# A change to a kernel

A Trainium2 kernel in raw Bass. Each change is traced through the code before it is run; then its result is given, and at the end why.

## The inputs

From the reference program:

~~~python
kernel_name = 'mk_dlrm_tower_d1_rec_r8_42eb0e'
~~~

The reference program's inputs, by name, type and shape:

~~~text
dense_ctx: float32 [512, 16]
ids: int32 [512, 39]
tbl_0: float32 [125000, 16]
tbl_1: float32 [12500, 16]
tbl_2: float32 [1250, 16]
tbl_3: float32 [1000, 16]
tbl_4: float32 [1250, 16]
tbl_5: float32 [1000, 16]
tbl_6: float32 [125000, 16]
tbl_7: float32 [1250, 16]
tbl_8: float32 [1250, 16]
tbl_9: float32 [125000, 16]
tbl_10: float32 [125000, 16]
tbl_11: float32 [12500, 16]
tbl_12: float32 [1250, 16]
tbl_13: float32 [125000, 16]
tbl_14: float32 [1000, 16]
tbl_15: float32 [125000, 16]
tbl_16: float32 [1250, 16]
tbl_17: float32 [1000, 16]
tbl_18: float32 [1250, 16]
tbl_19: float32 [1250, 16]
tbl_20: float32 [1000, 16]
tbl_21: float32 [1250, 16]
tbl_22: float32 [1000, 16]
tbl_23: float32 [125000, 16]
tbl_24: float32 [125000, 16]
tbl_25: float32 [1250, 16]
tbl_26: float32 [1250, 16]
tbl_27: float32 [125000, 16]
tbl_28: float32 [1000, 16]
tbl_29: float32 [125000, 16]
tbl_30: float32 [1250, 16]
tbl_31: float32 [1000, 16]
tbl_32: float32 [1250, 16]
tbl_33: float32 [1000, 16]
tbl_34: float32 [1250, 16]
tbl_35: float32 [125000, 16]
tbl_36: float32 [125000, 16]
tbl_37: float32 [1250, 16]
tbl_38: float32 [1250, 16]
W_top1: float32 [272, 512]
b_top1: float32 [512]
W_top2: float32 [512, 256]
b_top2: float32 [256]
W_top3: float32 [256, 1]
L0_rec_W0: float32 [1, 1521, 128]
L0_rec_W1: float32 [1, 4992, 128]
~~~

## The kernel

This version passes the check below. Parts that the changes do not touch are left out, as marked.

~~~python
from contextlib import ExitStack
import concourse.bass as bass
from concourse import mybir
F32 = mybir.dt.float32
BF16 = mybir.dt.bfloat16
F16 = mybir.dt.float16
F32R = mybir.dt.float32r
I32 = mybir.dt.int32
U8 = mybir.dt.uint8
ACT = mybir.ActivationFunctionType
ALU = mybir.AluOpType
B, M, D = 512, 39, 16
H = 128
CH = 128
NCH = B // CH
BB = 32
NB = CH // BB
GB = 8
NG = BB // GB
COLS = BB * D
P3 = 3 * M
PAIRS = M * (M + 1) // 2
NT = -(-PAIRS // 128)
FULL = NT - 1
LEFT = PAIRS - 128 * FULL
ROWS = [128] * FULL + [96]
DVE_ROUNDS = (1, 3, 5)
ACT_TO = [n - sum(m < n for m in DVE_ROUNDS) for n in range(NT + 1)]
DVE_TO = [n - ACT_TO[n] for n in range(NT + 1)]
LAG = 2
LAG1 = 4
CUTS = (0, 32, 39)
SEAMS = (1,)
SPLIT_AT = (4, 6)
TURNS = ((0, 5), (5, 11), (11, 16))
G_AT = 4
G_KEPT = 2
XT_AT = 4
SPREAD_AT = 5
MO = M + 1
QB = GB // 2
QC = MO * QB
HALF = D * QB
XBUFS = 3
K = NCH * NB
TILES = NT * K
RING = 4
RING2 = 8
HOT = 5
LATER = 4
DENSE, F1, F2 = 16, 512, 256
M1, M2 = F1 // 128, F2 // 128
SP = 125
VOCAB = [125000, 12500, 1250, 1000, 1250, 1000, 125000, 1250, 1250, 125000, 125000, 12500, 1250, 125000, 1000, 125000,
         1250, 1000, 1250, 1250, 1000, 1250, 1000, 125000, 125000, 1250, 1250, 125000, 1000, 125000, 1250, 1000, 1250,
         1000, 1250, 125000, 125000, 1250, 1250]
ORDER = [f for v in (1250, 1000) for f in range(M) if VOCAB[f] == v] + [f for f in range(M) if VOCAB[f] > 1250]
SETS = [(0, 8, 10), (8, 8, 10), (16, 9, 8)]
PAIRS_OF = [rows // 2 for _, _, rows in SETS]
E = 3 * 16
NS = 25
PARTS = (0, 3, 2, 2)
LATE_AT = (NT + 1, 2 * NT + 3)
IDS_HELD = 24
LOOK_AT = 4
SLOTS = LATER * sum(PARTS)
HEAD_SLOTS = 16
PIECES = ((0, 16), (16, NS), (NS, M))
ACT_FIELDS = 5
def build_tower(nc, ids, tables, pair_w_a, pair_w_b, touches, select, w1, w_top1, w_dense, w_top2, b_top2, w_top3,
                dense_t, ident_b, ident_f, own_row, ident_h, row_ids, small_tables, y):
    with ExitStack() as ctx:
        def sb(name, shape, dt=F32):
            return ctx.enter_context(nc.sbuf_tensor(name, shape, dt))
        def bank(name):
            return ctx.enter_context(nc.psum_tensor(name, [128, 512], F32))
        def sem(name):
            return ctx.enter_context(nc.semaphore(name))
        ids_sb = sb("ids_sb", [128, NCH * M], I32)
        pair_w_hi = sb("pair_w_hi", [128, NT, H], F32R)
        pair_w_lo = sb("pair_w_lo", [128, FULL, H], F32R)
        sel = sb("sel", [P3, NT, 128], BF16)
        odd = sb("odd", [128, NCH, NS], I32)
        later_ids = sb("later_ids", [SP, IDS_HELD, CH], F16)
        row_id = sb("row_id", [SP, len(SETS), max(PAIRS_OF)])
        tab_parts0 = sb("tab_parts0", [SP, 8, 10, 3, D], BF16)
        tab_parts1 = sb("tab_parts1", [SP, 8, 10, 3, D], BF16)
        half_h = sb("half_h", [128, NCH, NS], F16)
        eye_h = sb("eye_h", [128, 128], F16)
        later_hot = sb("later_hot", [SP, HOT, LATER, CH], BF16)
        later_low = sb("later_low", [128, LATER * max(PARTS) * D], I32)
        wt1 = sb("wt1", [128, 2, F1])
        wtd = sb("wtd", [128, F1])
        wt2 = sb("wt2", [128, M1, F2])
        bt2 = sb("bt2", [128, M2])
        wt3 = sb("wt3", [128, M2])
        dense_sb = sb("dense_sb", [128, B])
        dense_h1 = sb("dense_h1", [128, M1, B - CH])
        idb = sb("idb", [128, 128], BF16)
        idf = sb("idf", [128, 128])
        emb = sb("emb", [128, NCH * M * D])
        rest = sb("rest", [128, M * D])
        later_looked = rest[:, 0:LATER * max(PARTS) * E].rearrange("b (f q d) -> b f q d", q=3, d=D)
        parts = sb("parts", [128, D, 3, M], BF16)
        x3 = sb("x3", [P3, 2, NB * NG * 2, D, QB], BF16)
        own = sb("own", [128, QB])
        xblk = sb("xblk", [128, XBUFS, NG, QB, MO])
        with ExitStack() as early:
            def sb_early(name, shape, dt=F32):
                return early.enter_context(nc.sbuf_tensor(name, shape, dt))
            wa = sb_early("wa", [128, NT, H])
            wb = sb_early("wb", [128, NT, H])
            touch = sb_early("touch", [128, NT, M])
            half_i = sb_early("half_i", [128, NCH, NS], I32)
            looked = sb_early("looked", [128, NS, 3, D])
            low_word = sb_early("low_word", [128, NS * D], I32)
            tab = [sb_early(f"tab{n}", [SP, w, rows, D]) for n, (_, w, rows) in enumerate(SETS)]
            tab_parts = [tab_parts0, tab_parts1, sb_early("tab_parts2", [SP, *SETS[2][1:], 3, D], BF16)]
            onehot = [sb_early(f"onehot{n}", [SP, PAIRS_OF[n], SETS[n][1], CH], BF16) for n in range(len(SETS))]
            pair_w = sb_early("pair_w", [128, NT, H])
        prod = sb("prod", [128, RING, COLS])
        prod_hi = sb("prod_hi", [128, RING2, COLS], F32R)
        prod_lo = sb("prod_lo", [128, RING2, COLS], F32R)
        g_sb = sb("g_sb", [128, 2, MO, CH])
        x1h = sb("x1h", [H, COLS])
        x1_t = sb("x1_t", [128, NG * H])
        z2 = emb[:, 0:CH]
        h1 = emb[:, CH:CH + F1].rearrange("p (m b) -> p m b", m=M1)
        y_sb = emb[0:1, CH + F1:CH + F1 + B]
        h2 = dense_sb[:, 0:M2 * CH].rearrange("p (m b) -> p m b", m=M2)
        w1_sb = sb("w1_sb", [128, M, H])
        pair_bank = [bank("pair_bank0"), bank("pair_bank1")]
        turn_bank = bank("turn_bank")
        x1_banks = [bank("x1_bank0"), bank("x1_bank1")]
        g_bank = [bank("g_bank0"), bank("g_bank1")]
        misc_bank = bank("misc_bank")
        h1_banks = ([turn_bank] * M1, [pair_bank[0], pair_bank[1], x1_banks[1], misc_bank])
        h2_banks = ([turn_bank] * M2, [turn_bank, g_bank[0]])
        y_bank = (turn_bank, g_bank[1])
        dense_bank = [g_bank[0], g_bank[1], x1_banks[1], turn_bank]
        id_bank = [turn_bank, x1_banks[0], g_bank[1], misc_bank]
        later_id_bank = [g_bank[0], x1_banks[1]]
        look_bank = [(pair_bank[0], pair_bank[1]), (g_bank[0], turn_bank), (x1_banks[0], g_bank[1])]
        ids_in = sem("ids_in")
        pair_w_in = sem("pair_w_in")
        row_id_in = sem("row_id_in")
        eye_in = sem("eye_in")
        ids_halved = sem("ids_halved")
        half_ok = sem("half_ok")
        odd_ok = sem("odd_ok")
        id_spread = sem("id_spread")
        tab_in = [sem(f"tab_in{n}") for n in range(len(SETS))]
        tab_hi = sem("tab_hi")
        tab_low = sem("tab_low")
        tab_low_rest = sem("tab_low_rest")
        onehot_done = sem("onehot_done")
        looked_up = sem("looked_up")
        looked_ok = sem("looked_ok")
        picked = sem("picked")
        low_ok = sem("low_ok")
        words_done = sem("words_done")
        small_in = sem("small_in")
        w1_in = sem("w1_in")
        idf_in = sem("idf_in")
        mlp_in = sem("mlp_in")
        dense_in = sem("dense_in")
        dense_mm = sem("dense_mm")
        dense_dve = sem("dense_dve")
        dense_act = sem("dense_act")
        h1_sum = sem("h1_sum")
        gathered = [[sem(f"gathered{c}_{p}") for p in range(len(SPLIT_AT) if c else 1)] for c in range(NCH)]
        split_first_done = sem("split_first_done")
        split_left = sem("split_left")
        split_mid = sem("split_mid")
        split_done = sem("split_done")
        turned = sem("turned")
        x3_a = sem("x3_a")
        x3_b = sem("x3_b")
        pair_sel = sem("pair_sel")
        sq_done = sem("sq_done")
        hi_act = sem("hi_act")
        hi_dve = sem("hi_dve")
        lo_done = sem("lo_done")
        pair_w_sum = sem("pair_w_sum")
        touched = sem("touched")
        pair_w_done = sem("pair_w_done")
        pair_w_split = sem("pair_w_split")
        own_in = sem("own_in")
        xt_done = sem("xt_done")
        xblk_ones = sem("xblk_ones")
        xblk_done = sem("xblk_done")
        l1_done = sem("l1_done")
        later_spread = sem("later_spread")
        later_ids_ok = sem("later_ids_ok")
        later_hot_done = sem("later_hot_done")
        later_row = sem("later_row")
        x1_kept = sem("x1_kept")
        x1_turned = sem("x1_turned")
        x1_done = sem("x1_done")
        g_mm = sem("g_mm")
        g_act = sem("g_act")
        g_dve = sem("g_dve")
        z2_mm = sem("z2_mm")
        z2_done = sem("z2_done")
        h1_mm = sem("h1_mm")
        h1_done = sem("h1_done")
        h2_mm = sem("h2_mm")
        h2_done = sem("h2_done")
        y_mm = sem("y_mm")
        y_kept = sem("y_kept")
        y_out = sem("y_out")
        def wait(eng, s, value):
            if value > 0:
                eng.wait_ge(s, value)
        def upper(ap):
            return ap.bitcast(BF16).rearrange("p (n two) -> p n two", two=2)[:, :, 1]
        def by_d(ap):
            return ap.rearrange("p (i d) -> p d i", d=D)
        def low_bytes(ap):
            return ap.rearrange("p f r d -> p (f r d)").bitcast(U8).rearrange(
                "p (n d four) -> p n four d", d=D, four=4)[:, :, 0:2, :]
        def pieces(c):
            return len(PIECES) + c * len(SPLIT_AT)
        def wait_whole(eng, c, f1):
            if c == 0 or PARTS[c]:
                eng.wait_ge(words_done, lookups(c) if c or f1 == M else sum(f + w <= f1 for f, w, _ in SETS))
            if c:
                for p in range(len(SPLIT_AT)):
                    if CUTS[p + 1] <= f1:
                        eng.wait_ge(gathered[c][p], 16 * (CUTS[p + 1] - max(CUTS[p], first_gathered(c))))
            elif f1 == M:
                eng.wait_ge(gathered[0][0], gathers(0))
        def piece(c, f1):
            return pieces(c - 1) + CUTS.index(f1) if c else [end for _, end in PIECES].index(f1) + 1
        def piece_of(c, f):
            return [f < end for end in CUTS[1:]].index(True) if c else 0
        def rows_before(n):
            return sum(PAIRS_OF[:n])
        def halved(bank):
            return bank[0:SP, :].bitcast(F16)
        def bank_fields(n):
            w = SETS[n][1]
            m = -(-w // 2)
            return (look_bank[n][0], 0, m), (look_bank[n][1], m, w - m)
        def looked_rows(bank, fields, row):
            return bank[:, 0:fields * 2 * E].rearrange("b (f r e) -> b f r e", r=2, e=E)[:, :, row, :]
        def nth(c, part):
            return sum(PARTS[:c]) + part
        def picks(c, part):
            return len(SETS) + nth(c, part) + 1
        def first_gathered(c):
            return LATER * PARTS[c] if c else NS
        def look_step(c, part):
            return ((c - 1) * NB + part + (c > 1 and PARTS[c] < 3)) * NT + LOOK_AT
        def look_at(n):
            return [(c, part) for c in range(1, NCH) for part in range(PARTS[c]) if look_step(c, part) == n]
        def looks_ahead_of(n):
            return sum(look_step(c, part) < n for c in range(1, NCH) for part in range(PARTS[c]))
        def hot_at(n):
            return [(c, part, r) for c in range(1, NCH) for part in range(PARTS[c]) for r in range(HOT)
                    if max(look_step(c, part) - 6 + r, (c - 1) * NB * NT) == n]
        def later_cols(f):
            return g_bank[f // 2][:, f % 2 * 2 * E:(f % 2 + 1) * 2 * E]
        def later_rows(half, row):
            return looked_rows(g_bank[half], 2, row)
        def turned_x1(k):
            return x1_banks[0 if k == K - 1 else k % 2]
        def lookups(c):
            return len(SETS) + sum(parts > 0 for parts in PARTS[:c + 1])
        def gathers(c):
            return 16 * (M - first_gathered(c))
        def turn_banks(c):
            return (x1_banks[0], misc_bank, pair_bank[0]) if c else (turn_bank, misc_bank, pair_bank[0])
        def turned_x(c, part):
            d0, d1 = TURNS[part]
            return (x3[:, c % 2, :, d0:d1, :].rearrange("p g d b -> p d g b"),
                    turn_banks(c)[part][0:P3, 0:(d1 - d0) * CH // 2].bitcast(BF16).rearrange(
                        "p (d g b) -> p d g b", g=NB * NG * 2, b=QB))
        def ended(k):
            return (k + 1) % NB == 0 and (k + 1) // NB in SEAMS
        def block_rows(k):
            return x3[:, k // NB % 2, k % NB * NG * 2:(k % NB + 1) * NG * 2, :, :].rearrange("p g d b -> p (g d b)")
        def hi(n):
            return prod_hi[0:ROWS[n % NT], n % RING2, :]
        def lo(n):
            return prod_lo[:, n % RING2, :] if n % NT < FULL else prod_hi[32:64, n % RING2, :]
        def g_cols(k, pair, half):
            b0 = (k % NB) * BB + pair * 2 * GB
            return g_sb[:, k // NB % 2, :, b0:b0 + 2 * GB].rearrange("p i (g h b) -> p i g h b", g=2, b=QB)[:, :, :, half, :]
        def g_out(k, pair, half):
            if k == K - 1 and pair == 1:
                return (turned_x1(k) if half else misc_bank)[:, 0:2 * QC]
            if pair == 1 and not ended(k):
                return x1_banks[k % 2][:, 0:2 * QC] if half else misc_bank[:, QC:3 * QC]
            return g_bank[half][:, 0:2 * QC]
        def g_bank_cols(k, pair, half):
            return g_out(k, pair, half).rearrange("p (g b i) -> p i g b", g=2, b=QB)
        def x1_halves(k):
            return (slice(0, COLS // 2), slice(COLS // 2, COLS)) if k == K - 1 else (slice(0, COLS),)
        block = ctx.enter_context(nc.Block())
        @block.sync
        def _(sp):
            sp.dma_start(ids_sb[:, :], ids).then_inc(ids_in, 16)
            sp.dma_start(eye_h[:, :], ident_h).then_inc(eye_in, 16)
            sp.dma_start(row_id[:, :, :], row_ids).then_inc(row_id_in, 16)
            sp.dma_start(own[:, :], own_row).then_inc(own_in, 16)
            for n, (f0, w, rows) in enumerate(SETS):
                for at in (slice(0, 112), slice(112, SP)):
                    sp.dma_start(tab[n][at, :, :, :], small_tables[n][at]).then_inc(tab_in[n], 16)
            sp.dma_start(idb[:, :], ident_b).then_inc(small_in, 16)
            sp.wait_ge(onehot_done, PAIRS_OF[0])
            sp.dma_start(wa[:, :, :], pair_w_a).then_inc(pair_w_in, 16)
            sp.dma_start(wb[:, :, :], pair_w_b).then_inc(pair_w_in, 16)
            sp.dma_start(touch[:, :, :], touches).then_inc(pair_w_in, 16)
            sp.dma_start(sel[:, :, :], select).then_inc(small_in, 16)
            sp.dma_start(wtd[:, :], w_dense).then_inc(dense_in, 16)
            sp.dma_start(dense_sb[:, :], dense_t).then_inc(dense_in, 16)
            sp.wait_ge(gathered[0][0], gathers(0))
            sp.dma_start(idf[:, :], ident_f).then_inc(idf_in, 16)
            for k in range(3):
                sp.wait_ge(xblk_done, k + 1)
                if k == 0:
                    sp.wait_ge(touched, 1)
                    sp.wait_ge(looked_up, len(SETS))
                    sp.wait_ge(pair_w_sum, 1)
                    sp.dma_start(w1_sb[:, :, :], w1.rearrange("(i j) h -> j i h", i=M)).then_inc(w1_in, 16)
                if k == 1:
                    sp.dma_start(wt1[:, :, :], w_top1.rearrange("(k p) n -> p k n", p=128)).then_inc(mlp_in, 16)
                if k == 2:
                    sp.dma_start(wt2[:, :, :], w_top2.rearrange("(k p) n -> p k n", p=128)).then_inc(mlp_in, 16)
                    sp.dma_start(bt2[:, :], b_top2).then_inc(mlp_in, 16)
                    sp.dma_start(wt3[:, :], w_top3).then_inc(mlp_in, 16)
            sp.wait_ge(y_kept, NCH)
            sp.dma_start(y, y_sb[:, :]).then_inc(y_out, 16)
            sp.wait_ge(y_out, 16)
        @block.gpsimd
        def _(pool):
            pool.wait_ge(ids_in, 16)
            for c in range(NCH):
                for f in range(first_gathered(c), M):
                    at = (c * M + f) * D
                    pool.indirect_dma_start(
                        out=emb[:, at:at + D], out_offset=None, in_=tables[f],
                        in_offset=bass.IndirectOffsetOnAxis(ap=ids_sb[:, c * M + f:c * M + f + 1], axis=0),
                    ).then_inc(gathered[c][piece_of(c, f)], 16)
        @block.tensor
        def _(pe):
            def turn(c, part):
                pe.wait_ge(split_first_done, pieces(c))
                pe.wait_ge(split_mid, pieces(c))
                pe.wait_ge(split_done, pieces(c))
                kept = 2 * (c * NB - (1 if c in SEAMS else 2))
                if c and part == 0:
                    pe.wait_ge(g_dve, kept)
                if c and part == 1:
                    pe.wait_ge(g_act, kept)
                d0, d1 = TURNS[part]
                out = turn_banks(c)[part][0:P3, :].bitcast(BF16).rearrange("p (d b) -> p d b", b=CH)
                for d in range(d0, d1):
                    mm = pe.transpose(out[:, d - d0, :], parts[:, d, :, :].rearrange("b q i -> b (q i)"), idb[:, :])
                mm.then_inc(turned, 1)
            def select_pair(n):
                k, t = divmod(n, NT)
                if n % (NT * NB) == 0:
                    pe.wait_ge(x3_a, 2 * (k // NB + 1))
                    pe.wait_ge(x3_b, k // NB + 1)
                wait(pe, sq_done, n - 1)
                pe.matmul(pair_bank[n % 2][0:ROWS[t], :], sel[:, t, 0:ROWS[t]], block_rows(k),
                          start=True, stop=True).then_inc(pair_sel, 1)
            def turn_x(k):
                wait(pe, xblk_done, k)
                pe.wait_ge(x3_b, k // NB + 1)
                wait(pe, g_act, 2 * (k - 1))
                for g in range(NG):
                    mm = pe.matmul(misc_bank[:, g * MO:g * MO + M], block_rows(k)[:, g * H:(g + 1) * H],
                                   sel[:, 0, 0:M], start=True, stop=True)
                mm.then_inc(xt_done, 1)
            def layer1(n):
                k, t = divmod(n, NT)
                pe.wait_ge(lo_done, n + 1)
                if t == 0:
                    wait(pe, x1_done, k - 1)
                    wait(pe, g_dve, 2 * (k - 1))
                    if k == 1:
                        pe.wait_ge(dense_act, 2)
                p = slice(0, ROWS[t])
                mm = pe.matmul(x1_banks[k % 2][:, :], pair_w_hi[p, t, :], hi(n), start=(t == 0), stop=(t == FULL))
                if t < FULL:
                    pe.matmul(x1_banks[k % 2][:, :], pair_w_hi[p, t, :], lo(n), start=False, stop=False)
                    mm = pe.matmul(x1_banks[k % 2][:, :], pair_w_lo[p, t, :], hi(n), start=False, stop=False)
                mm.then_inc(l1_done, 1)
            def turn_x1(k):
                pe.wait_ge(x1_kept, k + 1)
                if k == K - 1:
                    pe.wait_ge(g_dve, 2 * k)
                for g in range(NG):
                    if k == K - 1 and g == NG // 2:
                        pe.wait_ge(x1_kept, K + 1)
                    mm = pe.transpose(turned_x1(k)[:, g * H:(g + 1) * H], x1h[:, g * 128:(g + 1) * 128], idf[:, :])
                mm.then_inc(x1_turned, 1)
            def contract_d(k, pair):
                if k == 0 and pair == 0:
                    pe.wait_ge(dense_dve, 2)
                if pair == 0:
                    pe.wait_ge(x1_done, k + 1)
                    pe.wait_ge(xblk_done, k + 1 if ended(k) else min(k + 2, K))
                    pe.wait_ge(picked, len(SETS) + looks_ahead_of((k + 2) * NT))
                    wait(pe, g_act, 2 * k)
                    wait(pe, g_dve, 2 * k)
                elif k == K - 1:
                    pe.wait_ge(x1_done, K + 1)
                elif ended(k):
                    pe.wait_ge(g_act, 2 * k + 1)
                    pe.wait_ge(g_dve, 2 * k + 1)
                for at in range(2):
                    g = 2 * pair + at
                    for half in range(2):
                        rows = slice(half * HALF, (half + 1) * HALF)
                        mm = pe.matmul(g_out(k, pair, half)[:, at * QC:(at + 1) * QC], x1_t[rows, g * H:(g + 1) * H],
                                       xblk[rows, k % XBUFS, g, :, :].rearrange("p b i -> p (b i)"), start=True, stop=True)
                mm.then_inc(g_mm, 1)
            def look_up_later(c, part):
                pe.wait_ge(picked, len(SETS) + nth(c, part))
                pe.wait_ge(dense_dve, 2)
                k = look_step(c, part) // NT
                kept = 2 * k if k and ended(k - 1) else 2 * (k - 1)
                wait(pe, g_act, kept)
                wait(pe, g_dve, kept)
                for r in range(HOT):
                    pe.wait_ge(later_hot_done, HOT * nth(c, part) + r + 1)
                    for f in range(LATER):
                        rows = tab_parts[part // 2][:, LATER * (part % 2) + f, 2 * r:2 * r + 2, :, :]
                        mm = pe.matmul(later_cols(f), later_hot[:, r, f, :],
                                       rows.rearrange("p r q d -> p (r q d)"), start=(r == 0 and f % 2 == 0),
                                       stop=(r == HOT - 1 and f % 2 == 1))
                    mm.then_inc(later_row, 1)
            def spread_later(q, bank):
                for s in range(8 * q, min(8 * q + 8, SLOTS)):
                    c = [s < LATER * sum(PARTS[:n + 1]) for n in range(NCH)].index(True)
                    f = s - LATER * sum(PARTS[:c])
                    mm = pe.transpose(halved(bank)[:, s % 8 * CH:(s % 8 + 1) * CH],
                                      half_h[:, c, f:f + 1].to_broadcast([128, SP]), eye_h[:, :])
                mm.then_inc(later_spread, 1)
            def layer2(c, i0, i1):
                if i0 == 0:
                    pe.wait_ge(g_act, 2 * NB * (c + 1))
                    pe.wait_ge(g_dve, 2 * NB * (c + 1))
                    wait(pe, y_kept, c)
                for i in range(i0, i1):
                    mm = pe.matmul(turn_bank[:, 0:CH], w1_sb[:, i, :], g_sb[:, c % 2, i, :], start=(i == 0), stop=(i == M - 1))
                if i1 == M:
                    mm.then_inc(z2_mm, 1)
            def columns(banks, m):
                return banks[m][:, m * CH:(m + 1) * CH]
            def h1_part(c, m, part, last=False):
                cols = slice(m * 128, (m + 1) * 128)
                w, rows = ((wtd[:, cols], dense_sb[:, c * CH:(c + 1) * CH]), (wt1[:, 0, cols], g_sb[:, c % 2, M, :]),
                           (wt1[:, 1, cols], z2[:, :]))[part]
                return pe.matmul(columns(h1_banks[last], m), w, rows, start=(part == (not last)), stop=(part == 2))
            def dense_part(m):
                pe.matmul(dense_bank[m][:, 0:B - CH], wtd[:, m * 128:(m + 1) * 128], dense_sb[:, 0:B - CH], start=True,
                          stop=True).then_inc(dense_mm, 1)
            def mlp1(c):
                pe.wait_ge(z2_done, c + 1)
                for m in range(M1):
                    for part in (1, 2):
                        mm = h1_part(c, m, part)
                    mm.then_inc(h1_mm, 1)
            def last_mlp1():
                for m in range(M1):
                    h1_part(NCH - 1, m, 1, True)
                pe.wait_ge(z2_done, NCH)
                for m in range(M1):
                    h1_part(NCH - 1, m, 2, True).then_inc(h1_mm, 1)
            def mlp2(c, last=False):
                if not last:
                    pe.wait_ge(h1_done, M1 * (c + 1))
                for m in range(M2):
                    for q in range(M1):
                        if last and m == 0:
                            pe.wait_ge(h1_done, M1 * c + q + 1)
                        mm = pe.matmul(columns(h2_banks[last], m), wt2[:, q, m * 128:(m + 1) * 128], h1[:, q, :],
                                       start=(q == 0), stop=(q == M1 - 1))
                    mm.then_inc(h2_mm, 1)
            def mlp3(c, last=False):
                if not last:
                    pe.wait_ge(h2_done, M2 * (c + 1))
                for q in range(M2):
                    if last:
                        pe.wait_ge(h2_done, M2 * c + q + 1)
                    mm = pe.matmul(y_bank[last][0:1, 0:CH], wt3[:, q:q + 1], h2[:, q, :], start=(q == 0),
                                   stop=(q == M2 - 1))
                mm.then_inc(y_mm, 1)
            def seam(c):
                n, k = c * NB * NT, c * NB
                for m in range(n - LAG1, n):
                    layer1(m)
                    if m % NT == G_AT:
                        contract_d(k - 2, 0)
                        contract_d(k - 2, 1)
                turn_x1(k - 1)
                contract_d(k - 1, 0)
                turn(c, 0)
                pe.wait_ge(xblk_done, k)
                turn(c, 1)
                pe.wait_ge(sq_done, n - 1)
                turn(c, 2)
                contract_d(k - 1, 1)
                select_pair(n)
                select_pair(n + 1)
                layer2(c - 1, 0, 4)
                select_pair(n + 2)
                layer2(c - 1, 4, 8)
                select_pair(n + 3)
                layer2(c - 1, 8, 13)
            def step(n):
                c, j, t = n // (NT * NB), n // NT % NB, n % NT
                m = n - LAG1
                k, u = divmod(m, NT)
                if c in SEAMS and j == 0 and t < LAG1:
                    if t == 0:
                        seam(c)
                    return
                late = 1 <= c < NCH and j == 0
                if late and t == 0:
                    layer1(m)
                    layer1(m + 1)
                    pe.wait_ge(x1_done, n // NT - 1)
                    turn(c, 0)
                    pe.wait_ge(xblk_done, n // NT)
                    turn(c, 1)
                    pe.wait_ge(sq_done, n - 1)
                    turn(c, 2)
                    layer1(m + 2)
                if n < TILES:
                    select_pair(n)
                if m >= 0 and (not late or t >= LAG1):
                    layer1(m)
                if late and t == 1:
                    layer1(m + 2)
                if t == XT_AT and n < TILES:
                    turn_x(n // NT)
                for part in look_at(n):
                    look_up_later(*part)
                if u == 0 and k >= 1 and not ended(k - 1):
                    turn_x1(k - 1)
                if u == G_AT and k >= 1 and not ended(k - 1):
                    contract_d(k - 1, 0)
                    contract_d(k - 1, 1)
                if n >= TILES:
                    return
                if n in LATE_AT:
                    pe.wait_ge(dense_act, 2)
                    pe.wait_ge(later_ids_ok, HEAD_SLOTS // 8 + LATE_AT.index(n))
                    spread_later(HEAD_SLOTS // 8 + LATE_AT.index(n), turn_bank)
                if c in SEAMS and 13 + 3 * (NT * j + t - LAG1) < M:
                    layer2(c - 1, 13 + 3 * (NT * j + t - LAG1), min(16 + 3 * (NT * j + t - LAG1), M))
                if j == 2 and c >= 1 and c not in SEAMS:
                    layer2(c - 1, 3 * t, 3 * t + 3)
                if j == 3 and c >= 1 and t < 6 and c not in SEAMS:
                    layer2(c - 1, 21 + 3 * t, 24 + 3 * t)
                if j == 0 and c >= 2 and t == 2:
                    mlp1(c - 2)
                if j == 0 and c >= 2 and t == 6:
                    mlp2(c - 2)
                if j == 1 and c >= 2 and t == 3:
                    mlp3(c - 2)
            pe.wait_ge(eye_in, 16)
            pe.wait_ge(half_ok, 1)
            for f in range(NS):
                mm = pe.transpose(halved(id_bank[f // 8])[:, f % 8 * CH:(f % 8 + 1) * CH],
                                  half_h[:, 0, f:f + 1].to_broadcast([128, SP]), eye_h[:, :])
                if f % 8 == 7 or f == NS - 1:
                    mm.then_inc(id_spread, 1)
                if f == 7:
                    for q in range(HEAD_SLOTS // 8):
                        spread_later(q, later_id_bank[q])
            for n in range(len(SETS)):
                pe.wait_ge(tab_hi, n + 1)
                pe.wait_ge(tab_low, n + 1)
                if n == 1:
                    pe.wait_ge(later_ids_ok, 1)
                if n == 2:
                    pe.wait_ge(tab_low_rest, 1)
                    pe.wait_ge(onehot_done, rows_before(3))
                for r in range(PAIRS_OF[n]):
                    pe.wait_ge(onehot_done, rows_before(n) + r + 1)
                    for bank, first, fields in bank_fields(n):
                        for f in range(fields):
                            rows = tab_parts[n][:, first + f, 2 * r:2 * r + 2, :, :]
                            mm = pe.matmul(bank[:, f * 2 * E:(f + 1) * 2 * E], onehot[n][:, r, first + f, :],
                                           rows.rearrange("p r q d -> p (r q d)"), start=(r == 0 and f == 0),
# ... lines 593 to 601 left out
            pe.wait_ge(small_in, 32)
            pe.wait_ge(picked, len(SETS))
            pe.wait_ge(dense_in, 32)
            dense_part(0)
            dense_part(1)
            for part in range(len(TURNS)):
                turn(0, part)
            step(0)
# ... lines 610 to 642 left out
        def _(dve):
            def split_rest(c, f0=0, f1=M):
                fields = slice(f0 * D, f1 * D)
                wait_whole(dve, c, f1)
                wait(dve, split_mid, pieces(c - 1) if c else 0)
                x = emb[:, c * M * D + f0 * D:c * M * D + f1 * D]
                dve.tensor_tensor(rest[:, fields], x, upper(x), ALU.subtract).then_inc(split_left, 1)
            def split_lo(c, f0=0, f1=M):
                fields = slice(f0 * D, f1 * D)
                dve.wait_ge(split_left, piece(c, f1))
                wait(dve, turned, len(TURNS) * c)
                dve.tensor_tensor(parts[:, :, 2, f0:f1], by_d(rest[:, fields]), by_d(upper(rest[:, fields])),
                                  ALU.subtract).then_inc(split_done, 1)
            def halve_ids():
                dve.wait_ge(ids_in, 16)
                small = ids_sb[:, :].rearrange("b (c f) -> b c f", c=NCH)[:, :, 0:NS]
                dve.tensor_scalar(half_i[:, :, :], small, 1, None, ALU.logical_shift_right).then_inc(ids_halved, 1)
                dve.wait_ge(ids_halved, 1)
                dve.tensor_copy(half_h[:, :, :], half_i[:, :, :]).then_inc(half_ok, 1)
                dve.tensor_scalar(odd[:, :, :], small, 1, None, ALU.bitwise_and).then_inc(odd_ok, 1)
            def one_hot(n):
                w = SETS[n][1]
                dve.wait_ge(id_spread, n + 1 if w == 8 else n + 2)
                for r in range(PAIRS_OF[n]):
                    for f0 in range(0, w, 8):
                        f1 = min(f0 + 8, w)
                        last = dve.tensor_scalar(onehot[n][:, r, f0:f1, :].rearrange("p w b -> p (w b)"),
                                                 halved(id_bank[n + f0 // 8])[:, 0:(f1 - f0) * CH], row_id[:, n, r:r + 1],
                                                 None, ALU.is_equal)
                    last.then_inc(onehot_done, 1)
            def keep_low_rest():
                dve.wait_ge(tab_in[2], 32)
                dve.tensor_copy(tab_parts[2][:, ACT_FIELDS:, :, 1:3, :].rearrange("p f r q d -> p (f r) q d"),
                                low_bytes(tab[2][:, ACT_FIELDS:, :, :])).then_inc(tab_low_rest, 1)
            def pick(n):
                dve.wait_ge(odd_ok, 1)
                dve.wait_ge(looked_ok, n + 1)
                for bank, first, fields in bank_fields(n):
                    f0 = SETS[n][0] + first
                    last = dve.copy_predicated(looked[:, f0:f0 + fields, :, :].rearrange("b f q d -> b f (q d)"),
                                               odd[:, 0, f0:f0 + fields].unsqueeze(2).to_broadcast([128, fields, E]),
                                               looked_rows(bank, fields, 1))
                last.then_inc(picked, 1)
            def pick_later(c, part):
                dve.wait_ge(looked_ok, picks(c, part))
                for half in range(2):
                    f0 = LATER * part + 2 * half
                    last = dve.copy_predicated(later_looked[:, f0:f0 + 2, :, :].rearrange("b f q d -> b f (q d)"),
                                               odd[:, c, f0:f0 + 2].unsqueeze(2).to_broadcast([128, 2, E]),
                                               later_rows(half, 1))
                last.then_inc(picked, 1)
            def words(n, c=0):
                f0, w = (0, LATER * PARTS[c]) if c else SETS[n][:2]
                done = lookups(c) if c else n + 1
                dve.wait_ge(picked, picks(c, PARTS[c] - 1) if c else n + 1)
                low, words_in = (later_low[:, 0:w * D], later_looked[:, 0:w, :, :]) if c else (
                    low_word[:, f0 * D:(f0 + w) * D], looked[:, f0:f0 + w, :, :])
                dve.scalar_tensor_tensor(low.rearrange("b (f d) -> b f d", d=D), words_in[:, :, 2, :], 256.0,
# ... lines 701 to 706 left out
            def keep_turned(c):
                for part in (0, 2):
                    dve.wait_ge(turned, len(TURNS) * c + part + 1)
                    dve.tensor_copy(*turned_x(c, part)).then_inc(x3_a, 1)
            def later_one_hot(c, part, r):
                at = HOT * nth(c, part) + r
                dve.wait_ge(later_ids_ok, LATER * nth(c, part) // 8 + 1)
                s = LATER * nth(c, part) % IDS_HELD
                wait(dve, later_row, at + 1 - HOT)
                dve.tensor_scalar(later_hot[:, r, :, :].rearrange("p w b -> p (w b)"),
                                  later_ids[:, s:s + LATER, :].rearrange("p w b -> p (w b)"),
                                  row_id[:, 0, r:r + 1], None, ALU.is_equal).then_inc(later_hot_done, 1)
            def round_hi(n):
                k, t = divmod(n, NT)
                dve.wait_ge(sq_done, n + 1)
                wait(dve, l1_done, n + 1 - RING2)
                dve.tensor_copy(hi(n), prod[0:ROWS[t], n % RING, :]).then_inc(hi_dve, 1)
            def take_lo(n):
                k, t = divmod(n, NT)
                if t in DVE_ROUNDS:
                    dve.wait_ge(hi_dve, len(DVE_ROUNDS) * k + DVE_TO[t + 1])
                else:
                    dve.wait_ge(hi_act, (NT - len(DVE_ROUNDS)) * k + ACT_TO[t + 1])
                wait(dve, l1_done, n + 1 - RING2)
                rows = slice(0, 128) if t < FULL else slice(32, 64)
                dve.tensor_tensor(lo(n), prod[rows, n % RING, :], prod_hi[rows, n % RING2, :],
                                  ALU.subtract).then_inc(lo_done, 1)
            def tile(n):
                if n < TILES + 1 and (n - 1) % NT in DVE_ROUNDS:
                    round_hi(n - 1)
                if LAG <= n < TILES + LAG and not (n % (NT * NB) == 0 and NT * NB <= n < TILES or n % (NT * NB) == 1 and NT * NB <= n < TILES):
                    take_lo(n - LAG)
            def spread_x(k):
                dve.wait_ge(xt_done, k + 1)
                wait(dve, g_mm, 2 * (k - XBUFS + 1))
                x_turned = misc_bank[:, 0:NG * MO].rearrange("p (g i) -> p g i", g=NG)[:, :, 0:M]
                dve.tensor_tensor(xblk[:, k % XBUFS, :, :, 0:M], x_turned.unsqueeze(2).to_broadcast([128, NG, QB, M]),
                                  own[:, :].unsqueeze(1).unsqueeze(3).to_broadcast([128, NG, QB, M]),
                                  ALU.mult).then_inc(xblk_done, 1)
            def keep_g(k, pair):
                dve.wait_ge(g_mm, 2 * k + pair + 1)
                dve.tensor_copy(g_cols(k, pair, 1), g_bank_cols(k, pair, 1)).then_inc(g_dve, 1)
# ... lines 749 to 762 left out
            def step(n):
                c, j, t = n // (NT * NB), n // NT % NB, n % NT
                k = n // NT
                splits = j == 3 and c + 1 < NCH
                looks = PARTS[c + 1] if c + 1 < NCH else 0
                seam = c in SEAMS and j == 0
                if c >= 1 and j == 0 and t == 0:
                    keep_turned(c)
                    if seam:
                        keep_g(k - 1, 1)
                    else:
                        take_lo(n - 1)
                tile(n)
                for part in look_at(n - 1):
                    pick_later(*part)
                if t == G_KEPT and k >= 2 and not ended(k - 1) and not ended(k - 2):
                    keep_g(k - 2, 0)
                    keep_g(k - 2, 1)
# ... lines 781 to 786 left out
                if look_at(n - 2) and look_at(n - 2)[0][1] == looks - 1:
                    words(0, c + 1)
                for p in range(len(SPLIT_AT) - 1):
                    if splits and t == SPLIT_AT[p]:
                        split_rest(c + 1, CUTS[p], CUTS[p + 1])
# ... lines 792 to 803 left out
            def keep_dense(m):
                dve.wait_ge(dense_mm, m + 1)
                dve.tensor_copy(dense_h1[:, m, :], dense_bank[m][:, 0:B - CH]).then_inc(dense_dve, 1)
            halve_ids()
            dve.wait_ge(row_id_in, 16)
            for n in range(len(SETS)):
                one_hot(n)
            dve.wait_ge(own_in, 16)
# ... lines 812 to 853 left out
        def _(act):
            def keep_turned(c):
                act.wait_ge(turned, len(TURNS) * c + 2)
                act.activation(*turned_x(c, 1), ACT.Copy).then_inc(x3_b, 1)
            def split_first(c, f0=0, f1=M):
                wait_whole(act, c, f1)
                wait(act, turned, len(TURNS) * c)
                act.activation(parts[:, :, 0, f0:f1],
                               by_d(upper(emb[:, c * M * D + f0 * D:c * M * D + f1 * D])), ACT.Copy).then_inc(split_first_done, 1)
            def split_second(c, f0=0, f1=M):
                act.wait_ge(split_left, piece(c, f1))
                wait(act, turned, len(TURNS) * c)
                act.activation(parts[:, :, 1, f0:f1],
                               by_d(upper(rest[:, f0 * D:f1 * D])), ACT.Copy).then_inc(split_mid, 1)
            def square(n):
                t = n % NT
                act.wait_ge(pair_sel, n + 1)
                wait(act, lo_done, n + 1 - RING)
                act.activation(prod[0:ROWS[t], n % RING, :], pair_bank[n % 2][0:ROWS[t], :], ACT.Square).then_inc(sq_done, 1)
            def round_hi(n):
                act.wait_ge(sq_done, n + 1)
                wait(act, l1_done, n + 1 - RING2)
                act.activation(hi(n), prod[0:ROWS[n % NT], n % RING, :], ACT.Copy).then_inc(hi_act, 1)
            def tile(n):
                if n == 1:
                    round_hi(0)
                if n < TILES:
                    square(n)
                if n >= 2 and (n - 1) % NT not in DVE_ROUNDS and not (n % (NT * NB) == 0 and n < TILES):
                    round_hi(n - 1)
            def keep_x1h(k):
                act.wait_ge(l1_done, NT * (k + 1))
                wait(act, x1_turned, k)
                for cols in x1_halves(k):
                    act.activation(x1h[:, cols], x1_banks[k % 2][:, cols], ACT.Copy).then_inc(x1_kept, 1)
            def keep_x1(k):
                act.wait_ge(x1_turned, k + 1)
                wait(act, g_mm, 2 * k)
                for cols in x1_halves(k):
                    act.activation(x1_t[:, cols], turned_x1(k)[:, cols], ACT.Copy).then_inc(x1_done, 1)
            def keep_g(k, pair):
                act.wait_ge(g_mm, 2 * k + pair + 1)
                act.activation(g_cols(k, pair, 0), g_bank_cols(k, pair, 0), ACT.Copy).then_inc(g_act, 1)
            def keep_z2(c):
                act.wait_ge(z2_mm, c + 1)
                act.activation(z2[:, :], turn_bank[:, 0:CH], ACT.Copy).then_inc(z2_done, 1)
            def relu2(c, last=False):
                for m in range(M2):
                    act.wait_ge(h2_mm, M2 * c + (m + 1 if last else M2))
                    act.activation(h2[:, m, :], h2_banks[last][m][:, m * CH:(m + 1) * CH], ACT.Relu,
                                   bias=bt2[:, m:m + 1]).then_inc(h2_done, 1)
            def keep_y(c, last=False):
                act.wait_ge(y_mm, c + 1)
                act.activation(y_sb[:, c * CH:(c + 1) * CH], y_bank[last][0:1, 0:CH], ACT.Copy).then_inc(y_kept, 1)
            def keep_later_ids(q, bank):
                act.wait_ge(later_spread, q + 1)
                s0, s1 = 8 * q, min(8 * q + 8, SLOTS)
                if s1 > IDS_HELD:
                    act.wait_ge(later_hot_done, HOT * PARTS[1])
                    s0, s1 = s0 - IDS_HELD, s1 - IDS_HELD
                act.activation(later_ids[:, s0:s1, :].rearrange("p w b -> p (w b)"), halved(bank)[:, 0:(s1 - s0) * CH],
                               ACT.Copy).then_inc(later_ids_ok, 1)
            def step(n):
# ... lines 917 to 925 left out
                for part in look_at(n - 1):
                    keep_looked_later(*part)
                if t == 3 and k >= 1 and not ended(k - 1):
                    square(n)
                    keep_x1h(k - 1)
                    round_hi(n - 1)
                else:
                    tile(n)
                if t == G_KEPT and k >= 2 and not ended(k - 1) and not ended(k - 2):
                    keep_g(k - 2, 0)
                    keep_g(k - 2, 1)
                if t == 5 and k >= 1 and not ended(k - 1):
                    keep_x1(k - 1)
                if t == 1 and j == 1 and c >= 2:
                    relu2(c - 2)
                if t == 4 and j == 1 and c >= 2:
                    keep_y(c - 2)
                if n - 1 in LATE_AT:
                    keep_later_ids(HEAD_SLOTS // 8 + LATE_AT.index(n - 1), turn_bank)
                for p in range(len(SPLIT_AT) - 1):
                    if splits and t == SPLIT_AT[p]:
                        split_first(c + 1, CUTS[p], CUTS[p + 1])
                    if splits and t == SPLIT_AT[p] + 1:
                        split_second(c + 1, CUTS[p], CUTS[p + 1])
                if splits and t == NT - 1:
# ... lines 951 to 958 left out
                    if c + 1 in SEAMS:
                        keep_g(k, 0)
                    else:
                        round_hi(n)
            def keep_dense(m):
                act.wait_ge(dense_mm, m + 1)
                act.activation(dense_h1[:, m, :], dense_bank[m][:, 0:B - CH], ACT.Copy).then_inc(dense_act, 1)
            def keep_table(n):
                act.wait_ge(tab_in[n], 32)
                f, r = SETS[n][1:]
                act.activation(tab_parts[n][:, :, :, 0, :].rearrange("p f r d -> p (f r) d"),
                               upper(tab[n][:, :, :, :].rearrange("p f r d -> p (f r d)")).rearrange("p (n d) -> p n d", d=D),
                               ACT.Copy).then_inc(tab_hi, 1)
                mine = slice(0, f if n < 2 else ACT_FIELDS)
                act.activation(tab_parts[n][:, mine, :, 1:3, :].rearrange("p f r q d -> p (f r) q d"),
                               low_bytes(tab[n][:, mine, :, :]), ACT.Copy).then_inc(tab_low, 1)
            def keep_looked_up(n):
                act.wait_ge(looked_up, n + 1)
                for bank, first, fields in bank_fields(n):
                    f0 = SETS[n][0] + first
                    last = act.activation(looked[:, f0:f0 + fields, :, :].rearrange("b f q d -> b f (q d)"),
                                          looked_rows(bank, fields, 0), ACT.Copy)
                last.then_inc(looked_ok, 1)
            def keep_looked_later(c, part):
                act.wait_ge(later_row, HOT * (nth(c, part) + 1))
                act.wait_ge(split_done, pieces(c - 1))
                for half in range(2):
                    f0 = LATER * part + 2 * half
                    last = act.activation(later_looked[:, f0:f0 + 2, :, :].rearrange("b f q d -> b f (q d)"),
                                          later_rows(half, 0), ACT.Copy)
                last.then_inc(looked_ok, 1)
# ... lines 990 to 1026 left out
def kernel(**inputs):
# ... lines 1028 to 1033 left out
    def give(name, a):
        arrays[name] = np.ascontiguousarray(a)
        args.append(nc.dram_tensor(name, arrays[name].shape, mybir.dt.from_np(arrays[name].dtype),
                                   kind="ExternalInput").ap())
        return args.pop()
# ... lines 1039 to 1042 left out
    small_tables = [give(f"small_{n}", np.stack([x[f"tbl_{f}"].reshape(SP, rows, D) for f in ORDER[f0:f0 + w]], axis=1))
                    for n, (f0, w, rows) in enumerate(SETS)]
    row_ids = np.zeros((SP, len(SETS), max(PAIRS_OF)), np.float32)
    for n, pairs in enumerate(PAIRS_OF):
        row_ids[:, n, :pairs] = np.arange(SP * pairs).reshape(SP, pairs)
# ... lines 1048 to 1055 left out
    for copy in range(3):
        n = np.arange(128 * FULL if copy else 0, PAIRS)
        t, r = n // 128, n % 128 + 32 * copy
        w_a[t, r], w_b[t, r] = w0[at[i[n]] * M + at[j[n]]], w0[at[j[n]] * M + at[i[n]]]
# ... lines 1060 to 1081 left out
    own_row = give("own_row", np.tile(np.eye(QB, dtype=np.float32), (128 // QB, 1)))
    y = nc.dram_tensor("y", (1, B), F32, kind="ExternalOutput").ap()
# ... lines 1084 to 1088 left out
~~~

## The check

Each version is built for the chip and then run in the instruction-level simulator with its race detector on. The run must end, and the outputs must be finite and agree with the reference within bounds. A version can fail by a data race, a semaphore race, a deadlock, NaN or inf, wrong values, a read of memory that it has not written, or a refusal by the build. The simulator fills memory that was never written with NaN and refuses most reads of bytes that still belong to an earlier tile. The race detector takes semaphore waits and drains, with what follows from them, as order. Queue order serves between TensorE's matmuls and transposes, except in the row-tile case below; on another engine it does not order a compute instruction's write after an earlier compute instruction's read, whatever the distance. It also counts as data races, when nothing orders them, two engines on one PSUM bank and 32-partition quadrant, reads included; two matmuls from different row tiles of one tiling mode into one bank and quadrant; and two Pool instructions in which different Q7 cores both read or both write the same 16 partitions, the cores being counted from each operand's start partition. A wait on an engine's compute instruction covers its earlier compute instructions. Most reads of SBUF or PSUM bytes last written under another tensor's name are refused, padding included.

## Change 1, to the kernel above

~~~diff
--- before.py
+++ after.py
@@ -59,8 +59,8 @@
 PAIRS_OF = [rows // 2 for _, _, rows in SETS]
 E = 3 * 16
 NS = 25
-PARTS = (0, 3, 2, 2)
-LATE_AT = (NT + 1, 2 * NT + 3)
+PARTS = (0, 3, 3, 3)
+LATE_AT = (NT + 1, 2 * NT + 3, 2 * NT + 5)
 IDS_HELD = 24
 LOOK_AT = 4
 SLOTS = LATER * sum(PARTS)
@@ -404,7 +404,7 @@
                 if pair == 0:
                     pe.wait_ge(x1_done, k + 1)
                     pe.wait_ge(xblk_done, k + 1 if ended(k) else min(k + 2, K))
-                    pe.wait_ge(picked, len(SETS) + looks_ahead_of((k + 2) * NT))
+                    pe.wait_ge(picked, len(SETS) + looks_ahead_of((k + (1 if ended(k) else 2)) * NT))
                     wait(pe, g_act, 2 * k)
                     wait(pe, g_dve, 2 * k)
                 elif k == K - 1:
~~~

### Trace

1. Hunk 1 sets `PARTS` to (0, 3, 3, 3) and adds 2*NT+5 = 19 to `LATE_AT`. It touches `SLOTS`, gathers, look steps, `later_ids`, `later_hot`, `later_looked` (over `rest`), `later_low`, `turn_bank`, g_bank, and the later_*, looked_ok, picked and gathered counts. Hunk 2 lowers the `picked` wait in `contract_d` for an ended k.

2. Sizes. NT = 7, a chunk is 28 steps, and SLOTS goes from 28 to 36. `max(PARTS)` stays 3, so `later_low` keeps 192 words and `later_looked` keeps 12*48 = 576 of `rest`'s 624 columns. No buffer grows.

3. Are fields 8..11 of chunks 2 and 3 written once each? `first_gathered` is now 12, so Pool sends 20 gathers in the first piece. `wait_whole` asks 16*(32-12) = 320, the same number. Part 2 reads `tab_parts[1]` fields 0..3, the right table, and `row_id[:, 0, r]` serves both ten-row sets. `words(0, c)` takes width 12, as it does for chunk 1; its last lines are left out.

4. Identifier slots. Chunks start at slots 0, 12 and 24. q=2 covers 16..23 at PE step 8, q=3 covers 24..31 at step 17, and the new q=4 covers 32..35 at step 19. q=3 lands in held slots 0..7 and q=4 in 8..11. Could q=4 overwrite slots 8..11 before (1,2) reads them? ACT waits `later_hot_done` >= 15, which is all of chunk 1, made by DVE at step 16. Readers nth 3, 5, 6, 7 and 8 wait `later_ids_ok` >= 2, 3, 4, 4 and 5, with s = 12, 20, 0, 4 and 8. Each count covers its slots.

5. `turn_bank`: the step-19 spread waits `later_ids_ok` >= 4, reached when ACT keeps q=3 at step 18. ACT keeps q=4 at step 20 after `later_spread` >= 5. `layer2(0, ...)` next writes the bank after `g_act` >= 8, which ACT raises later in its queue; a wait on an instruction covers its earlier ones. Closed.

6. Look steps. Chunk 1 has 4, 11, 18. Chunk 2 moves from 39, 46 to 32, 39, 46, and chunk 3 from 67, 74 to 60, 67, 74. One-hots for (2,0) fall at DVE steps 28, 28, 28, 29, 30; they need `later_row` 11..15, made at PE step 18. Those for (3,0), from step 56, need 26..30, made at step 46.

7. Does the seam deadlock? `contract_d(3, 0)` runs before step 32. With the old expression it would count looks below 35, four of them, and need `picked` 7 from a lookup issued later. The changed line counts below 28: three, so 6, raised by `pick_later(1, 2)` at DVE step 19. Only k=3 is ended. The others: k=4 at PE step 43 asks 3+5 = 8, with steps 32 and 39 already issued; k=6 at 57 asks 9; k=7 at 64 asks 10, with 60 issued; k=15 asks 12, the total. No cycle.

8. g_bank at step 32: k=4 and `ended(3)`, so kept = 8 on both semaphores, covering `keep_g(3, 1)`, which sits in g_bank. DVE keeps it at step 28, and `layer2` already waits for both. At 60, kept = 14, covering `contract_d(6)`, kept at step 58. At 46 it is 10, kept at 44; at 67 it is 16, kept at 65. `contract_d(4)` then overwrites only after `picked` 8. Since every user waits for the readers, no two engines share a bank and quadrant.

9. Is `rest` free when ACT writes it at step 33? It waits `split_done` >= pieces(1) = 5, covering DVE's reads and writes. ACT's own read in `split_second` needs more than queue order: `square(32)` waited `pair_sel` >= 33, and PE's `turn(1, ...)` before that waited `split_mid` >= 5. At 61 the same chain runs with pieces(2) = 7.

10. Progress at 32 and 33: PE's `layer1(28)` needs `lo_done` 29, given at DVE step 30. ACT takes the lookup before `square(33)`, and DVE's (2,1) hot r=0 needs `later_row` 16, from the step-32 lookup. At 60 the lookup precedes `turn_x1(7)` and needs neither its result nor a later step. The last lookup stays at 46 or 74, so `words` stays at 48 or 76, ahead of the split at t=4 of j=3. Parts of `step` are left out, so the calls there are not judged.

11. The riskiest access is the lookup at step 32 into g_bank right after the seam; `kept = 2 * k if k and ended(k - 1)` closes it, and the changed `picked` count removes the cycle. No fault found; the forecast is a pass.

Verdict before the run: it passes the check (chance of passing: 87 in 100).

### Result

The version passed the check. It also gave the right result on a Trainium2 chip.

## Why change 1 passed

A near version deadlocked:

~~~text
DeadlockException: Deadlock detected!
simulate(): machine quiescent with 7 timeline(s) still parked — deadlock:
  Core 0: PE waits for DVE, DVE waits for PE.
  Core 0: PE is stuck at I-972 (EventSemaphore, just before kernel.py:419): picked (Sem117) is 6 and must be >= 7. DVE I-2647 (CopyPredicated, kernel.py:690) would add 1, but comes 28 instructions after I-2604, where DVE is stuck; 5 more instructions would add to it.
  Core 0: DVE is stuck at I-2604 (TensorCopy, kernel.py:748): g_mm (Sem164) is 6 and must be >= 7. PE I-976 (Matmult, kernel.py:419) would add 1, but comes 4 instructions after I-972, where PE is stuck; 25 more instructions would add to it.
[cut]
~~~

From that version to this one:

~~~diff
--- before.py
+++ after.py
@@ -405,5 +405,5 @@
                     pe.wait_ge(x1_done, k + 1)
                     pe.wait_ge(xblk_done, k + 1 if ended(k) else min(k + 2, K))
-                    pe.wait_ge(picked, len(SETS) + looks_ahead_of((k + 2) * NT))
+                    pe.wait_ge(picked, len(SETS) + looks_ahead_of((k + (1 if ended(k) else 2)) * NT))
                     wait(pe, g_act, 2 * k)
                     wait(pe, g_dve, 2 * k)
~~~

The riskiest spot is the seam before chunk 1. With `PARTS` 3 for chunk 2, `look_step(2, 0)` becomes 32. `contract_d(3, 0)` is issued inside `seam(1)`, at PE step 28, before the lookup of step 32.

The near version asks `len(SETS) + looks_ahead_of((k + 2) * NT)`. Steps below 35 are 4, 11, 18 and 32, so the wait is 7. The seventh `picked` comes from `pick_later(2, 0)`. DVE reaches that only after `keep_g(3, 0)`, which waits `g_mm` >= 7 from the same `contract_d(3, 0)`. The message shows both halves: `picked` 6 of 7 on PE, `g_mm` 6 of 7 on DVE, and the needed CopyPredicated 28 instructions behind the stuck one.

The passing line counts below 28 for the ended k = 3, giving 6. That still covers the picks that read g_bank earlier. The lookup of step 32 is ordered after the contraction by `kept = 2 * k if k and ended(k - 1)`, that is 8 on `g_act` and `g_dve`.

The deciding rule comes from the code and the message: a wait may not need an increment queued behind an instruction that itself waits for work the waiter issues only after that wait.

The trace in hindsight. The forecast was right. Step 7 decided it: it derived 7 under the old count and 6 under the new, and the near run shows exactly those values. 

The slot, look-step, `later_ids_ok`, `kept` and `pieces` figures in steps 4 to 9 recount correctly. Step 4 passes over nth 4, which waits 3 with s = 16 and is also covered.

Steps 4, 6 and 10 place the one-hots by `hot_at`, whose call is in left-out lines; step 3 leans on `words`, partly left out. The pass settles for this version that these parts neither deadlock nor give wrong values, and the chip run also gave the right result.

To carry over. When a change adds or moves an early stage across a special-cased seam, recount every look-ahead wait for contractions issued before it, and check that the awaited increment is not queued behind an instruction waiting on that contraction; then check that a lowered count still covers the readers of the bank.
